# A change to a kernel

A Trainium2 kernel in raw Bass. Each change is traced through the code before it is run; then its result is given, and at the end why.

## The inputs

From the reference program:

~~~python
kernel_name = 'mk_perceiver_d2_seqx_r2_81bd69'
~~~

The reference program's inputs, by name, type and shape:

~~~text
x: float32 [4, 128, 512]
ctx_1024: float32 [4, 2048, 512]
mask_BxS2_bk0: bool [4, 2048]
L0_xattn_Wq: float32 [512, 512]
L0_xattn_bq: float32 [512]
L0_xattn_Wk: float32 [512, 512]
L0_xattn_bk: float32 [512]
L0_xattn_Wv: float32 [512, 512]
L0_xattn_bv: float32 [512]
L0_xattn_Wo: float32 [512, 512]
L0_xattn_bo: float32 [512]
L0_attn_mask: bool [1024, 1024]
L0_attn_Wq: float32 [512, 512]
L0_attn_bq: float32 [512]
L0_attn_Wk: float32 [512, 512]
L0_attn_bk: float32 [512]
L0_attn_Wv: float32 [512, 512]
L0_attn_bv: float32 [512]
L0_attn_Wo: float32 [512, 512]
L0_attn_bo: float32 [512]
L0_ffn_clip_x: float32 [1]
L0_ffn_clip_down: float32 [1]
L0_ffn_w_gate: float32 [1408, 512]
L0_ffn_w_up: float32 [1408, 512]
L0_ffn_w_down: float32 [512, 1408]
L1_xattn_ln_x_g: float32 [512]
L1_xattn_ln_x_b: float32 [512]
L1_xattn_ln_l_g: float32 [512]
L1_xattn_ln_l_b: float32 [512]
L1_xattn_Wq: float32 [512, 1024]
L1_xattn_Wkv: float32 [512, 2048]
L1_xattn_Wout: float32 [1024, 512]
L1_xattn_ln_o_g: float32 [512]
L1_xattn_ln_o_b: float32 [512]
L1_attn_W_qkv: float32 [1536, 512]
L1_attn_b_qkv: float32 [1536]
L1_ffn_w1: float32 [512, 2048]
L1_ffn_b1: float32 [2048]
L1_ffn_w2: float32 [2048, 512]
L1_ffn_b2: float32 [512]
~~~

## The kernel

This version passes the check below. Parts that the changes do not touch are left out, as marked.

~~~python
from contextlib import ExitStack
import concourse.bass as bass
from concourse import mybir
P = 128
B = 4
D = 512
KT = D // P
SKV = 2048
CH = 512
NCH = B * SKV // CH
H = 16
F0 = 1408
# ... lines 13 to 15 left out
BANK = 512
# ... lines 17 to 42 left out
    def sb(self, name, shape, dt=F32):
        return self.ctx.enter_context(self.nc.sbuf_tensor(f"{self.prefix}_{name}", shape, dt))
# ... lines 45 to 189 left out
def context_attention_0(nc, g, d):
    DH, HG, W = D // H, 4, 33
    UNITS = 8
# ... lines 193 to 195 left out
    with ExitStack() as ctx:
# ... lines 197 to 206 left out
        with ExitStack() as sub:
# ... lines 208 to 214 left out
            r = s.sb("r", [P, 4, 2 * BANK])
            p_hi, p_lo = s.sb("p_hi", [P, 4, 2 * BANK], F16), s.sb("p_lo", [P, 4, 2 * BANK], F16)
# ... lines 217 to 235 left out
            scores, neg_done, ln_done, exp_done = s.sem("scores"), s.sem("neg_done"), s.sem("ln_done"), s.sem("exp_done")
# ... lines 237 to 257 left out
            with nc.Block() as block:
# ... lines 259 to 323 left out
                def _(act):
# ... lines 325 to 338 left out
                    def below_zero(c, u):
# ... lines 340 to 347 left out
                        nc.scalar.activation(r[:, u % 4, :], r[:, u % 4, :], ACT.Exp, scale=-1.0)\
                            .then_inc(exp_done, 1)
# ... lines 350 to 374 left out
                def _(dve):
# ... lines 376 to 394 left out
                    def larger(c, u):
                        dve.wait_ge(exp_done, UNITS * c + u + 1)
# ... lines 397 to 449 left out
                def _(pe):
                    def project(c, n):
# ... lines 452 to 457 left out
                        elif n < 6:
# ... lines 459 to 462 left out
                        step = 0
                        for i, j in ((0, 0), (0, 1), (1, 0)):
                            for k in range(KT):
                                x = (c_hi, c_lo)[j][e]
                                if n < 4:
                                    mm = nc.tensor.matmul(out, wk[i][:, k, n * P:(n + 1) * P], x[:, k, :],
                                                          start=(step == 0), stop=(step == 11))
                                else:
                                    t = n - 4
                                    mm = nc.tensor.matmul(out, x[:, k, t * P:(t + 1) * P], wv[i][:, k, :],
                                                          start=(step == 0), stop=(step == 11))
                                step += 1
# ... lines 475 to 491 left out
                    def output(c, u):
# ... lines 493 to 498 left out
                        for h in range(8):
                            out = g.PS[:, O0 + half, h * W:(h + 1) * W]
                            for step, (p, v) in enumerate(((p_hi, v_hi), (p_lo, v_hi), (p_hi, v_lo))):
                                mm = nc.tensor.matmul(out, p[:, u % 4, h * P:(h + 1) * P],
                                                      v[e][:, t, 8 * half + h, :],
                                                      start=(u < 2 and h == 0 and step == 0),
                                                      stop=(u >= 6 and h == 7 and step == 2),
                                                      skip_group_check=True)
# ... lines 507 to 561 left out
def linear_attention_0(nc, g, d, qw):
    DH, HG, W = D // H, 4, 33
    with ExitStack() as ctx:
        m = Memory(nc, ctx, "l0")
        q, k, v = m.sb("q", [P, B, KT, HG * P]), m.sb("k", [P, KT, D]), m.sb("v", [P, B, H, W])
        with ExitStack() as sub:
# ... lines 568 to 574 left out
            product, neg_done, exp_done, pos_done, phi_done = s.sem("product"), s.sem("neg_done"), s.sem("exp_done"), s.sem("pos_done"), s.sem("phi_done")
# ... lines 576 to 582 left out
            with nc.Block() as block:
# ... lines 584 to 611 left out
                def _(act):
                    for n in range(2 * KT):
                        act.wait_ge(neg_done, n + 1)
                        nc.scalar.activation(ex[:, n, :], ex[:, n, :], ACT.Exp).then_inc(exp_done, 1)
                @block.vector
                def _(dve):
# ... lines 618 to 624 left out
                    def phi(n):
                        dve.wait_ge(pos_done, n + 1)
                        dve.wait_ge(exp_done, n + 1)
# ... lines 628 to 816 left out
def quantised_ffn_0(nc, g, d, qw):
    with ExitStack() as ctx:
# ... lines 819 to 849 left out
        ones, diag, sdb = m.sb("ones", [P, P]), m.sb("diag", [P, KT, P]), m.sb("sdb", [P, D])
        clip_exp, step, top_done, all_done = m.sem("clip_exp"), m.sem("step"), m.sem("top_done"), m.sem("all_done")
        zq_done, turned, copied_a, copied_v = m.sem("zq_done"), m.sem("turned"), m.sem("copied_a"), m.sem("copied_v")
        gates, ups, sil_done, h_done, hmax_done = m.sem("gates"), m.sem("ups"), m.sem("sil_done"), m.sem("h_done"), m.sem("hmax_done")
        ones_set, diag_done, spread, spread_out = m.sem("ones_set"), m.sem("diag_done"), m.sem("spread"), m.sem("spread_out")
        scale_done, hr_done, hc_done, hq_done = m.sem("scale_done"), m.sem("hr_done"), m.sem("hc_done"), m.sem("hq_done")
        downs, y_done, x_done = m.sem("downs"), m.sem("y_done"), m.sem("x_done")
        with nc.Block() as block:
            @block.gpsimd
            def _(pool):
                nc.gpsimd.memset(ones[:], 1.0).then_inc(ones_set, 1)
                hi, lo = g.next_weights[0]
                pool.wait_ge(diag_done, KT)
# ... lines 863 to 872 left out
            def _(act):
# ... lines 874 to 881 left out
                for i in range(FT0):
# ... lines 883 to 892 left out
                    elif i < 8:
# ... lines 894 to 903 left out
            def _(dve):
                count = [0]
                def one(ins):
                    ins.then_inc(step, 1)
                    count[0] += 1
                    dve.wait_ge(step, count[0])
                def act_scale(i):
# ... lines 911 to 914 left out
                    one(nc.vector.scalar_tensor_tensor(out=s_act[:, c], in0=g.PS[:, i, BANK - 1:BANK], scalar=1.0 / 127.0,
# ... lines 916 to 932 left out
                for k in range(KT):
                    nc.vector.tensor_scalar(diag[:, k, :], g.ident[:], sc["w_down"][:, k:k + 1], None, ALU.mult)\
                        .then_inc(diag_done, 1)
# ... lines 936 to 964 left out
            def _(pe):
                def over_partitions(i):
# ... lines 967 to 970 left out
                    nc.tensor.matmul(g.PS[:, i, BANK - 1:BANK], ones[0:1, :], peak[:, i:i + 1], start=True, stop=True)\
# ... lines 972 to 999 left out
                        pe.wait_ge(h_done, i - 3)
                    for k in range(KT):
                        mm = nc.tensor.matmul(g.PS[:, 4 + i % 4, :], q["w_up"][:, k, i * P:(i + 1) * P], zqT[:, k, :],
                                              start=(k == 0), stop=(k == KT - 1))
                    mm.then_inc(ups, 1)
                pe.wait_ge(ones_set, 1)
                pe.wait_ge(diag_done, KT)
                pe.wait_ge(sil_done, FT0)
                for k in range(KT):
                    mm = nc.tensor.matmul(g.PS[:, 3, k * P:(k + 1) * P], ones[:], diag[:, k, :], start=True, stop=True)
                mm.then_inc(spread, 1)
                for i in range(5):
                    if i >= 2:
                        pe.wait_ge(qw.copied, 2 * FT0 + i - 1)
                    qw.turn(g, pe, "w_down", i, (0, 2)[i % 2])
                over_partitions(1)
                for i in range(5, FT0):
                    if i >= 2:
                        pe.wait_ge(qw.copied, 2 * FT0 + i - 1)
                    qw.turn(g, pe, "w_down", i, (0, 2)[i % 2])
                pe.wait_ge(h_done, FT0)
                for b in range(B):
                    for i in range(FT0):
                        pe.wait_ge(hq_done, i + 1)
                        if b == 0:
                            pe.wait_ge(qw.copied, 2 * FT0 + i + 1)
                        mm = nc.tensor.matmul(g.PS[:, 4 + b, :], hq[:, i, b * P:(b + 1) * P], q["w_down"][:, i, :],
                                              start=(i == 0), stop=(i == FT0 - 1))
                    mm.then_inc(downs, 1)
def context_attention_1(nc, g, d):
    HF, DH, W = 2, 64, 65
    FT = H // HF
    NT = CH // P
    UNITS = 16
    GQ = 4
    RING, S0, O0 = 4, 4, 6
    NJ = NCH + 1
    TURN = UNITS - KT - 1
    SPREAD = (13, 5)
    RING_ORDER = []
    for j in range(NJ):
        for v in range(UNITS):
# ... lines 1042 to 1055 stand in the diff
    def side_of(v):
        return v % 2
    def tile_of(v):
        return (v % 8) // 2
    def group_of(v):
        return v // 8
    def batch_at(j, t):
        return batch_of(j - 1) if j >= 1 else t
    def diags_by(j, gp):
        return 2 * B + 2 * (j - 1) + gp + 1 if j >= 1 else B * (gp + 1)
    def sums_by(j, gp, side):
        return B * GQ + 4 * (j - 1) + 2 * gp + side + 1
    with ExitStack() as ctx:
        acc = Memory(nc, ctx, "a1").sb("acc", [P, B, H, W])
        weights_in = Memory(nc, ctx, "a1").sem("weights_in")
        wo, wqk = [g.next[:, 2 * i:2 * i + 2, :].rearrange("p i n -> p (i n)").bitcast(F32) for i in range(2)]
        wo, wqk = wo.rearrange("p (k n) -> p k n", k=FT), wqk.rearrange("p (k n) -> p k n", k=KT)
        loop = ctx.enter_context(ExitStack())
        m_ = Memory(nc, loop, "a1")
        q_hi, q_lo = m_.sb("q_hi", [P, B, FT, P], F16), m_.sb("q_lo", [P, B, FT, P], F16)
        top = m_.sb("top", [P, B, H])
        x_hi = [m_.sb(f"x_hi{i}", [P, KT, CH], F16) for i in range(2)]
        x_lo = [m_.sb(f"x_lo{i}", [P, KT, CH], F16) for i in range(2)]
        gx, bx, maskc = m_.sb("gx", [P, KT]), m_.sb("bx", [P, KT]), m_.sb("maskc", [P, NCH * NT])
        negones, ident2 = m_.sb("negones", [P, P], BF16), m_.sb("ident2", [P, DH], BF16)
        wk, wv = [[w[:].rearrange("p (k n) -> p k n", k=KT) for w in halves] for halves in g.next_weights]
        with ExitStack() as sub:
            s = Memory(nc, sub, "a1q")
            lT, wq, wq_in = s.sb("lT", [P, KT, D]), s.sb("wq", [P, KT, H * DH]), s.sem("wq_in")
            z, gl, bl = s.sb("z", [P, B, D]), s.sb("gl", [P, KT]), s.sb("bl", [P, KT])
            cols, mask8 = s.sb("cols", [P, 2, KT]), s.sb("mask8", [P, NCH * NT], U8)
            affine_in, cols_in, made = s.sem("affine_in"), s.sem("cols_in"), s.sem("made")
            layer_norm(nc, g, "a1in", g.x, z, lT, affine=(gl, bl), ready=(affine_in, 32), twice=True,
                       loads=[(gl[:], d["L1x_gl"], affine_in), (bl[:], d["L1x_bl"], affine_in),
                              (wq[:].rearrange("p k n -> p (k n)"), d["L1x_wq"], wq_in),
                              (cols[:, 0, :], d["L1x_gx"], cols_in), (cols[:, 1, :], d["L1x_bx"], cols_in),
                              (mask8[:], d["maskcol"], cols_in)])
            qf = s.sb("qf", [P, FT, D])
            product, q_done = s.sem("product"), s.sem("q_done")
            hi_done, lo_done, x_hi_done, x_lo_done = (s.sem("hi_done"), s.sem("lo_done"), s.sem("x_hi_done"),
                                                      s.sem("x_lo_done"))
            with nc.Block() as block:
# ... lines 1098 to 1101 left out
                def _(pe):
                    pe.wait_ge(wq_in, 16)
                    for f in range(FT):
# ... lines 1105 to 1108 left out
                    pe.wait_ge(hi_done, FT)
                    idle_matmuls(nc, g, 40)
                @block.scalar
                def _(act):
                    for f in range(FT):
# ... lines 1114 to 1119 left out
                @block.vector
                def _(dve):
                    nc.vector.memset(negones[:], -1.0).then_inc(made, 1)
                    nc.vector.tensor_tensor(ident2[:], g.identb[:, 0:DH], g.identb[:, DH:P], ALU.add).then_inc(made, 1)
                    dve.wait_ge(cols_in, 48)
                    nc.vector.tensor_scalar(gx[:], cols[:, 0, :], X_SCALE, None, ALU.mult).then_inc(made, 1)
                    nc.vector.tensor_scalar(bx[:], cols[:, 1, :], X_SCALE, None, ALU.mult).then_inc(made, 1)
                    nc.vector.tensor_scalar(maskc[:], mask8[:], -MASKED, MASKED, ALU.mult, ALU.add).then_inc(made, 1)
                    dve.wait_ge(x_hi_done, 1)
                    nc.vector.scalar_tensor_tensor(out=x_lo[0][:].rearrange("p k n -> p (k n)"),
                                                   in0=lT[:].rearrange("p k n -> p (k n)"), scalar=X_SCALE,
                                                   in1=x_hi[0][:].rearrange("p k n -> p (k n)"), op0=ALU.mult,
                                                   op1=ALU.subtract).then_inc(x_lo_done, 1)
                    for f in range(FT):
                        dve.wait_ge(hi_done, f + 1)
                        nc.vector.tensor_tensor(q_lo[:, :, f, :], qf[:, f, :].rearrange("p (b n) -> p b n", b=B),
                                                q_hi[:, :, f, :], ALU.subtract).then_inc(lo_done, 1)
        def mm_keys(out, e, f):
            step = 0
            for i, j in ((0, 0), (0, 1), (1, 0)):
                for k in range(KT):
                    mm = nc.tensor.matmul(out, wk[i][:, k, f * P:(f + 1) * P], (x_hi, x_lo)[j][e][:, k, :],
                                          start=(step == 0), stop=(step == 11))
                    step += 1
            return mm
        def mm_values(out, e, t, group):
            step = 0
            for i, j in ((0, 0), (0, 1), (1, 0)):
                for k in range(KT):
                    mm = nc.tensor.matmul(out, (x_hi, x_lo)[j][e][:, k, t * P:(t + 1) * P],
                                          wv[i][:, k, group * BANK:(group + 1) * BANK],
                                          start=(step == 0), stop=(step == 11))
                    step += 1
            return mm
        with ExitStack() as sub:
            s = Memory(nc, sub, "a1c")
            cf = s.sb("cf", [P, NT, D])
            mask8 = [s.sb(f"mask8{i}", [P, CH], U8) for i in range(2)]
            maskr = [s.sb(f"maskr{i}", [P, CH], BF16) for i in range(2)]
            junk = s.sb("junk", [P, CH], BF16)
            xf = s.sb("xf", [P, 2, CH])
            k_hi = [s.sb(f"k_hi{i}", [P, FT, CH], F16) for i in range(2)]
# ... lines 1162 to 1172 stand in the diff
            stats, mv, veps = s.sb("stats", [P, NT, 6]), s.sb("mv", [P, NT, 2]), s.sb("veps", [P, NT])
            lnv, y0, t1, t2, t3 = (s.sb(n, [P, NT]) for n in ("lnv", "y0", "t1", "t2", "t3"))
            rstd, nmr = s.sb("rstd", [P, NT]), s.sb("nmr", [P, NT])
            def half(h):
                return slice((h % 2) * DH, (h % 2 + 1) * DH)
            def build_diag(diagonal, tops, fs):
                n = fs.stop - fs.start
                return nc.vector.tensor_tensor(
                    diagonal[:, fs, :, :], ident2[:].unsqueeze(1).unsqueeze(1).to_broadcast([P, n, 2, DH]),
                    tops[:, :, fs].rearrange("p a f -> p f a").unsqueeze(3).to_broadcast([P, n, 2, DH]), ALU.mult)
            loaded, mask_in = s.sem("loaded"), [s.sem("mask_in0"), s.sem("mask_in1")]
            stats_done, aggr_done, var_done, ln_done, y0_done = (s.sem(n) for n in (
                "stats_done", "aggr_done", "var_done", "ln_done", "y0_done"))
            newton, z_done, turned, x_done, x_hi_done, x_lo_done = (s.sem(n) for n in (
                "newton", "z_done", "turned", "x_done", "x_hi_done", "x_lo_done"))
            k_product, k_hi_done, k_lo_done = s.sem("k_product"), s.sem("k_hi_done"), s.sem("k_lo_done")
            v_product, v_hi_done, v_lo_done = s.sem("v_product"), s.sem("v_hi_done"), s.sem("v_lo_done")
            plain, maskr_done, ctop_done = s.sem("plain"), s.sem("maskr_done"), s.sem("ctop_done")
            topb_done, drop_done, top_done, diag_done, alpha_done = (s.sem(n) for n in (
                "topb_done", "drop_done", "top_done", "diag_done", "alpha_done"))
            scores, exp_done, p_hi_done, p_lo_done = s.sem("scores"), s.sem("exp_done"), s.sem("p_hi_done"), s.sem("p_lo_done")
            outputs, scaled, acc_done = s.sem("outputs"), s.sem("scaled"), s.sem("acc_done")
            topx_in, side_done, ones_set = s.sem("topx_in"), s.sem("side_done"), s.sem("ones_set")
            spread, neg_done, based = s.sem("spread"), s.sem("neg_done"), s.sem("based")
            with nc.Block() as block:
                @block.sync
                def _(sp):
                    def load_context(c):
                        if c >= NCH:
                            return
                        if c >= 1:
                            sp.wait_ge(turned, 4 * c)
                        sp.dma_start(cf[:].rearrange("p t n -> p (t n)"), d["ctx"][c]).then_inc(loaded, 16)
                        if c >= 2:
                            sp.wait_ge(maskr_done, c - 1)
                        sp.dma_start(mask8[c % 2][:], d["maskrow"][c].broadcast_to([P, CH]))\
                            .then_inc(mask_in[c % 2], 16)
                    def tops(j, gp):
                        if j >= NJ:
                            return
                        fs = slice(4 * gp, 4 * gp + 4)
                        sp.wait_ge(topb_done, GQ * j + 2 * gp + 2)
                        if j >= 2:
                            sp.wait_ge(diag_done, diags_by(j - 1, gp))
# ... lines 1217 to 1225 left out
                    tops(0, 0)
                    load_context(1)
                    for j in range(NJ):
                        tops(j, 1)
                        tops(j + 1, 0)
                        load_context(j + 2)
                    sp.wait_ge(v_product, 8 * NJ)
                    sp.dma_start(wo, d["L1x_wo"].rearrange("p (k n) -> p k n", k=FT)).then_inc(weights_in, 16)
# ... lines 1234 to 1236 left out
                def _(pool):
# ... lines 1238 to 1261 left out
                    for j in range(NJ):
                        for v in range(UNITS):
                            pool.wait_ge(exp_done, UNITS * j + v + 1)
                            if j >= 1 or v >= 4:
                                pool.wait_ge(outputs, UNITS * j + v - 3)
                            nc.gpsimd.tensor_scalar(p_hi[:, v % 4, :], pf[:, v % 2, :], 1.0, 0.0, ALU.mult, ALU.add)\
# ... lines 1268 to 1275 left out
                def _(act):
# ... lines 1277 to 1282 left out
                    def evacuate(j, v):
                        e, n = j % 2, v // 2
                        if v % 2 == 0:
                            act.wait_ge(k_product, FT * j + n + 1)
# ... lines 1287 to 1291 left out
                            act.wait_ge(v_product, 8 * j + n + 1)
                            if j >= 2:
                                act.wait_ge(outputs, UNITS * (j - 1))
                            t, gp = n % NT, n // NT
                            nc.scalar.activation(v_hi[e][:, t, 8 * gp:8 * gp + 8, 0:DH],
                                                 g.PS[:, ring_bank("values", j, n), :].rearrange("p (h n) -> p h n", h=8),
                                                 ACT.Copy, scale=UNSCALE).then_inc(v_hi_done, 1)
                    def inverse_root(c):
                        act.wait_ge(var_done, c + 1)
                        nc.scalar.activation(lnv[:], veps[:], ACT.Ln).then_inc(ln_done, 1)
                        act.wait_ge(ln_done, c + 1)
                        nc.scalar.activation(y0[:], lnv[:], ACT.Exp, scale=-0.5).then_inc(y0_done, 1)
                    def shrink(j):
                        act.wait_ge(drop_done, GQ * j)
                        nc.scalar.activation(alpha[:, j % 2, :], drop[:, j % 2, :], ACT.Exp).then_inc(alpha_done, 1)
                    def probability(j, v):
                        act.wait_ge(scores, UNITS * j + v + 1)
                        if j >= 1 or v >= 2:
                            act.wait_ge(p_lo_done, UNITS * j + v - 1)
                        if j == 0:
                            nc.scalar.activation(pf[:, v % 2, :], g.PS[:, S0 + v % 2, :], ACT.Exp).then_inc(exp_done, 1)
                        else:
                            at = (j - 1) * NT + tile_of(v)
                            nc.scalar.activation(pf[:, v % 2, :], g.PS[:, S0 + v % 2, :], ACT.Exp,
                                                 bias=maskc[:, at:at + 1]).then_inc(exp_done, 1)
                    def keep_tops(j, gp):
                        for side in range(2):
                            act.wait_ge(spread, 4 * (j - 1) + 2 * gp + side + 1)
                            nc.scalar.copy(neg[:, gp, side, :], g.PS[:, ring_bank("tops", j, 2 * gp + side), :])\
                                .then_inc(neg_done, 1)
                    def base(j, v):
                        gp, side = group_of(v), side_of(v)
                        act.wait_ge(neg_done, 4 * (j - 1) + 2 * gp + side + 1)
                        act.wait_ge(exp_done, UNITS * j + v - 1)
                        nc.scalar.copy(g.PS[:, S0 + side, :], neg[:, gp, side, :]).then_inc(based, 1)
                    nc.scalar.preload_act_table_set(LN_EXP_SET)
                    inverse_root(0)
                    for v in range(UNITS):
                        evacuate(0, v)
                        if TURN <= v < TURN + KT:
                            context_f32(0, v - TURN)
                    for j in range(NJ):
# ... lines 1334 to 1349 stand in the diff
                            if j >= 1 and v == 5:
                                shrink(j)
                        if j + 1 < NJ:
                            evacuate(j + 1, UNITS - 1)
                @block.vector
                def _(dve):
                    def moments(c, t):
                        if t == 0:
                            dve.wait_ge(loaded, 16 * (c + 1))
                        if c >= 1:
                            dve.wait_ge(aggr_done, NT * (c - 1) + t + 1)
                        nc.vector.bn_stats(stats[:, t, :], cf[:, t, :]).then_inc(stats_done, 1)
                        if t < NT - 1:
                            return
                        for t in range(NT):
                            dve.wait_ge(stats_done, NT * c + t + 1)
                            if c >= 1:
                                dve.wait_ge(newton, 5 * c)
                            nc.vector.bn_aggr(mv[:, t, :], stats[:, t, :]).then_inc(aggr_done, 1)
                        dve.wait_ge(aggr_done, NT * (c + 1))
                        nc.vector.tensor_scalar(veps[:], mv[:, :, 1], EPS, None, ALU.add).then_inc(var_done, 1)
                    def newton_step(c):
                        dve.wait_ge(y0_done, c + 1)
                        if c >= 1:
                            dve.wait_ge(z_done, NT * c)
                        nc.vector.tensor_tensor(t1[:], veps[:], y0[:], ALU.mult).then_inc(newton, 1)
                        dve.wait_ge(newton, 5 * c + 1)
                        nc.vector.tensor_tensor(t2[:], t1[:], y0[:], ALU.mult).then_inc(newton, 1)
                        dve.wait_ge(newton, 5 * c + 2)
                        nc.vector.tensor_scalar(t3[:], t2[:], -0.5, 1.5, ALU.mult, ALU.add).then_inc(newton, 1)
                        dve.wait_ge(newton, 5 * c + 3)
                        nc.vector.tensor_tensor(rstd[:], y0[:], t3[:], ALU.mult).then_inc(newton, 1)
                        dve.wait_ge(newton, 5 * c + 4)
                        nc.vector.scalar_tensor_tensor(out=nmr[:], in0=mv[:, :, 0], scalar=-1.0, in1=rstd[:],
                                                       op0=ALU.mult, op1=ALU.mult).then_inc(newton, 1)
                    def context_lo(c, k):
                        dve.wait_ge(x_hi_done, KT * c + k + 1)
                        e = (c + 1) % 2
                        nc.vector.tensor_tensor(x_lo[e][:, k, :], xf[:, k % 2, :], x_hi[e][:, k, :], ALU.subtract)\
                            .then_inc(x_lo_done, 1)
                    def split_lo(j, v):
                        e, n = j % 2, v // 2
                        if v % 2 == 0:
                            dve.wait_ge(k_hi_done, FT * j + n + 1)
# ... lines 1394 to 1404 left out
                    def chunk_top(j, f):
# ... lines 1406 to 1408 left out
                        for h in (2 * f, 2 * f + 1):
                            dve.wait_ge(plain, H * j + h + 1)
                            bank = ring_bank("plain", j, h)
# ... lines 1412 to 1454 left out
                    def new_diag(j, gp):
                        fs = slice(4 * gp, 4 * gp + 4)
                        dve.wait_ge(topx_in, 64 * (2 * j + gp + 1))
                        if j == 0:
                            for b in range(B):
                                build_diag(diag0[b], topx0[:, :, b, :], fs).then_inc(diag_done, 1)
# ... lines 1461 to 1463 left out
                        build_diag(diag[j % 2], topx, fs).then_inc(diag_done, 1)
                    def p_low(j, v):
                        dve.wait_ge(p_hi_done, UNITS * j + v + 1)
                        nc.vector.tensor_tensor(p_lo[:, v % 4, :], pf[:, v % 2, :], p_hi[:, v % 4, :], ALU.subtract)\
# ... lines 1468 to 1505 left out
                    for j in range(NJ):
                        for v in range(UNITS):
                            if j + 1 < NJ and v >= 1:
# ... lines 1509 to 1519 left out
                            elif j >= 1:
                                p_low(j - 1, UNITS - 1)
                            if v == 0:
                                after_period(j, FT)
                            elif v % 2 == 0 and j + 1 < NJ:
# ... lines 1525 to 1527 left out
                            if v == 11 and j + 1 < NJ:
# ... lines 1529 to 1537 left out
                        if j + 1 < NJ:
# ... lines 1539 to 1543 left out
                def _(pe):
                    def freed(kind, j, n):
# ... lines 1546 to 1548 left out
                        kind, j, n = RING_ORDER[at]
                        if kind == "turn":
                            pe.wait_ge(x_done, KT * j + n + 1)
                        elif kind == "keys":
                            pe.wait_ge(k_lo_done, FT * j + n + 1)
                        elif kind == "values":
                            pe.wait_ge(v_lo_done, 8 * j + n + 1)
                        elif kind == "tops":
# ... lines 1557 to 1565 left out
                            mm = nc.tensor.transpose(g.PS[:, bank, t * P:(t + 1) * P],
                                                     cf[:, t, k * P:(k + 1) * P], g.ident[:])
                        mm.then_inc(turned, 1)
                    def plain_scores(j, f):
                        pe.wait_ge(k_hi_done, FT * j + f + 1)
                        for h in (2 * f, 2 * f + 1):
                            freed("plain", j, h)
                        if j == 0:
                            for b in range(B):
                                at = slice(b * P, (b + 1) * P)
                                for h in (2 * f, 2 * f + 1):
                                    mm = nc.tensor.matmul(g.PS[:, ring_bank("plain", 0, h), at], q_hi[half(h), b, f, :],
                                                          k_hi[0][half(h), f, at], start=True, stop=True)
                                    if b == B - 1:
                                        mm.then_inc(plain, 1)
                            return
                        for h in (2 * f, 2 * f + 1):
                            nc.tensor.matmul(g.PS[:, ring_bank("plain", j, h), :], q_hi[half(h), batch_at(j, 0), f, :],
                                             k_hi[j % 2][half(h), f, :], start=True, stop=True).then_inc(plain, 1)
                    def project(j, v):
                        e, n = j % 2, v // 2
                        if v == 0 and j >= 1:
                            pe.wait_ge(x_lo_done, KT * j)
                        if v % 2 == 0:
                            freed("keys", j, n)
                            mm_keys(g.PS[:, ring_bank("keys", j, n), :], e, n).then_inc(k_product, 1)
                        else:
                            freed("values", j, n)
                            mm_values(g.PS[:, ring_bank("values", j, n), :], e, n % NT, n // NT).then_inc(v_product, 1)
                        if TURN <= v < TURN + KT and j < NCH:
                            turn(j, v - TURN)
                    def spread_tops(j, gp):
                        pe.wait_ge(diag_done, diags_by(j, gp))
                        for side in range(2):
                            r = half(side)
                            freed("tops", j, 2 * gp + side)
                            nc.tensor.matmul(g.PS[:, ring_bank("tops", j, 2 * gp + side), :], negones[r, :],
                                             diag[j % 2][r, 4 * gp:4 * gp + 4, :, :].rearrange("p f a n -> p (f a n)"),
                                             start=True, stop=True).then_inc(spread, 1)
                    def score(j, v):
                        gp, t, e = group_of(v), tile_of(v), j % 2
# ... lines 1607 to 1621 stand in the diff
                        for i in range(4):
                            f = 4 * gp + i
                            for step, (k, q) in enumerate(((k_hi, q_hi), (k_hi, q_lo), (k_lo, q_hi))):
                                for side in range(2):
# ... lines 1626 to 1632 stand in the diff
                        t, gp, side = tile_of(v), group_of(v), side_of(v)
                        pe.wait_ge(v_lo_done, 8 * j + NT * gp + t + 1)
                        if j == 0:
                            first, last = True, True
                            if v >= 2:
                                pe.wait_ge(acc_done, v - 1)
                        else:
                            first, last = t == 0, t == NT - 1
                            if t == 0 and gp == 1:
                                pe.wait_ge(acc_done, sums_by(j, 0, side))
                            elif t == 0 and j >= 2:
                                pe.wait_ge(acc_done, sums_by(j - 1, 1, side))
                            elif t == 0:
                                pe.wait_ge(acc_done, B * GQ - 1 + side)
                        pe.wait_ge(p_lo_done, UNITS * j + v + 1)
                        for i in range(4):
                            h = 8 * gp + 2 * i + side
                            for step, (p, val) in enumerate(((p_hi, v_hi), (p_lo, v_hi), (p_hi, v_lo))):
                                mm = nc.tensor.matmul(g.PS[:, O0 + side, i * W:(i + 1) * W], p[:, v % 4, i * P:(i + 1) * P],
                                                      val[j % 2][:, t, h, :], start=(first and i == 0 and step == 0),
                                                      stop=(last and i == 3 and step == 2), skip_group_check=True)
                        mm.then_inc(outputs, 1)
                    LAG = 3
                    pe.wait_ge(ones_set, 4)
                    for v in range(UNITS):
                        if v % 2 == 0 and v >= 2:
                            plain_scores(0, v // 2 - 1)
                        project(0, v)
                    for j in range(NJ):
                        for v in range(UNITS):
                            if v % 2 == 0:
                                score(j, v)
                                if v == 0:
# ... lines 1666 to 1674 stand in the diff
                            elif j >= 1:
                                output(j - 1, UNITS - LAG + v)
                            if j + 1 < NJ:
                                project(j + 1, v)
                    for v in range(UNITS - LAG, UNITS):
                        output(NCH, v)
        loop.close()
        latents_tail(nc, g, d, acc, wo, wqk, weights_in)
def latents_tail(nc, g, d, acc, wo, wqk, weights_in):
    DHX, WX, FT = 64, 65, 8
    DH, HG, W = D // H, 4, 33
    N = B * KT
    RING = (5, 6, 7, 0, 1, 2)
    SCORES, TURNS, OUTS = (5, 6, 7), (3, 4), (0, 1, 2)
    with ExitStack() as ctx:
        s = Memory(nc, ctx, "lt")
        a, aT = s.sb("a", [P, B, H * DHX]), s.sb("aT", [P, FT, D])
        go, bo, bias, wv = s.sb("go", [P, D]), s.sb("bo", [P, D]), s.sb("bias", [P, 3 * D]), s.sb("wv", [P, KT, D])
        cs, sn = s.sb("cs", [P, DH // 2]), s.sb("sn", [P, DH // 2])
        rec, warm = s.sb("rec", [P, B, H]), s.sb("warm", [P, 1])
        o, z, zT = s.sb("o", [P, B, D]), s.sb("z", [P, 2, D]), s.sb("zT", [P, KT, D])
        ostats, omv, oveps = s.sb("ostats", [P, B, 6]), s.sb("omv", [P, B, 2]), s.sb("oveps", [P, B])
        ostd, orstd = s.sb("ostd", [P, B]), s.sb("orstd", [P, B])
        xstats, xmv, xveps = s.sb("xstats", [P, B, 6]), s.sb("xmv", [P, B, 2]), s.sb("xveps", [P, B])
        xstd, xrstd = s.sb("xstd", [P, B]), s.sb("xrstd", [P, B])
        raw, ta, tb = s.sb("raw", [P, 2, 2, D]), s.sb("ta", [P, 2, D]), s.sb("tb", [P, 2, D])
        rot, kd, v = s.sb("rot", [P, 2, 2, D]), s.sb("kd", [P, B, KT, HG * P]), s.sb("v", [P, B, H, W])
        top, srec = s.sb("top", [P, N, HG]), s.sb("srec", [P, B, H])
        p, pT = a[:, 0:2, :].rearrange("p b (i n) -> p (b i) n", i=2), a[:, 2:4, :].rearrange("p b (i n) -> p (b i) n", i=2)
        qT, y = aT[:, 0:KT, :], aT[:, KT:2 * KT, :].rearrange("p k (i n) -> p (k i) n", i=2)
        rows_in, wv_in, cleared, ones_set = (s.sem(n) for n in ("rows_in", "wv_in", "cleared", "ones_set"))
        rec_done, a_done, a_turned, aT_done = (s.sem(n) for n in ("rec_done", "a_done", "a_turned", "aT_done"))
        product, o_done, base_done = s.sem("product"), s.sem("o_done"), s.sem("base_done")
        ostats_done, omv_done, ovar_done, ostd_done, orstd_done, oz_done, og_done = (s.sem(n) for n in (
            "ostats_done", "omv_done", "ovar_done", "ostd_done", "orstd_done", "oz_done", "og_done"))
        x_done, xstats_done, xmv_done, xvar_done, xstd_done, xrstd_done, z_done = (s.sem(n) for n in (
            "x_done", "xstats_done", "xmv_done", "xvar_done", "xstd_done", "xrstd_done", "z_done"))
        z_turned, zT_done, projected, based = (s.sem(n) for n in ("z_turned", "zT_done", "projected", "based"))
        q_parts, k_parts, q_rot, k_rot = (s.sem(n) for n in ("q_parts", "k_parts", "q_rot", "k_rot"))
        q_turned, k_turned, q_out, k_out, warmed = (s.sem(n) for n in ("q_turned", "k_turned", "q_out", "k_out", "warmed"))
        scores, top_done, less_done, exp_done = (s.sem(n) for n in ("scores", "top_done", "less_done", "exp_done"))
# ... lines 1716 to 1736 left out
        with nc.Block() as block:
# ... lines 1738 to 1760 left out
            def _(pe):
# ... lines 1762 to 1770 left out
                def out_product(b):
# ... lines 1772 to 1776 left out
                    for k in range(FT):
                        mm = nc.tensor.matmul(g.PS[:, 3 + b % 2, :], aT[:, k, tokens(b)], wo[:, k, :],
                                              start=(k == 0), stop=(k == FT - 1))
# ... lines 1780 to 1825 left out
                def turn_p(n):
                    pe.wait_ge(exp_done, n + 1)
                    if n == 0:
                        pe.wait_ge(q_out, B)
                    elif n == 1:
# ... lines 1831 to 1837 left out
                def output(n):
# ... lines 1839 to 1842 left out
                    elif f % 2 == 0:
# ... lines 1844 to 1876 left out
            def _(act):
# ... lines 1878 to 1920 left out
                for n in range(N + 1):
                    if n < N:
                        act.wait_ge(less_done, n + 1)
                        nc.scalar.activation(p[:, n % 4, :], p[:, n % 4, :], ACT.Exp).then_inc(exp_done, 1)
# ... lines 1925 to 2172 left out
def program(nc, d, out):
    SPENT.clear()
    with ExitStack() as ctx:
# ... lines 2176 to 2178 left out
        g.PS = ctx.enter_context(nc.psum_tensor("PS", [P, 8, BANK], F32))
# ... lines 2180 to 2272 left out
~~~

## The check

Each version is built for the chip and then run in the instruction-level simulator with its race detector on. The run must end, and the outputs must be finite and agree with the reference within bounds. A version can fail by a data race, a semaphore race, a deadlock, NaN or inf, wrong values, a read of memory that it has not written, or a refusal by the build. The simulator fills memory that was never written with NaN and refuses most reads of bytes that still belong to an earlier tile. The race detector takes semaphore waits and drains, with what follows from them, as order. Queue order serves between TensorE's matmuls and transposes, except in the row-tile case below; on another engine it does not order a compute instruction's write after an earlier compute instruction's read, whatever the distance. It also counts as data races, when nothing orders them, two engines on one PSUM bank and 32-partition quadrant, reads included; two matmuls from different row tiles of one tiling mode into one bank and quadrant; and two Pool instructions in which different Q7 cores both read or both write the same 16 partitions, the cores being counted from each operand's start partition. A wait on an engine's compute instruction covers its earlier compute instructions. Most reads of SBUF or PSUM bytes last written under another tensor's name are refused, padding included.

## Change 1, to the kernel above

~~~diff
--- before.py
+++ after.py
@@ -1042,14 +1042,14 @@
             if v % 2 == 0 and (j >= 1 or v >= 2):
                 RING_ORDER.append(("plain", j if v else j - 1, v - 2 if v else H - 2))
                 RING_ORDER.append(("plain", j if v else j - 1, v - 1 if v else H - 1))
-            if j >= 1 and v == SPREAD[0]:
+            if 1 <= j < NCH and v == SPREAD[0]:
                 RING_ORDER += [("tops", j, 0), ("tops", j, 1)]
             if j >= 2 and v == SPREAD[1]:
                 RING_ORDER += [("tops", j - 1, 2), ("tops", j - 1, 3)]
             RING_ORDER.append(("values", j, v // 2) if v % 2 else ("keys", j, v // 2))
             if TURN <= v < TURN + KT and j < NCH:
                 RING_ORDER.append(("turn", j, v - TURN))
-    RING_ORDER += [("plain", NCH, H - 2), ("plain", NCH, H - 1), ("tops", NCH, 2), ("tops", NCH, 3)]
+    RING_ORDER += [("plain", NCH, H - 2), ("plain", NCH, H - 1)]
     PLACE = {use: n for n, use in enumerate(RING_ORDER)}
     def ring_bank(kind, j, n):
         return PLACE[(kind, j, n)] % RING
@@ -1162,11 +1162,13 @@
             k_lo = [s.sb(f"k_lo{i}", [P, FT, CH], F16) for i in range(2)]
             v_hi = [s.sb(f"v_hi{i}", [P, NT, H, W], F16) for i in range(2)]
             v_lo = [s.sb(f"v_lo{i}", [P, NT, H, W], F16) for i in range(2)]
-            pf, neg = s.sb("pf", [P, 2, BANK]), s.sb("neg", [P, 2, 2, BANK], BF16)
+            pf = s.sb("pf", [P, 2, BANK])
             p_hi, p_lo = s.sb("p_hi", [P, 4, BANK], F16), s.sb("p_lo", [P, 4, BANK], F16)
             diag = [s.sb(f"diag{i}", [P, FT, 2, DH], BF16) for i in range(2)]
             topb, topx = s.sb("topb", [P, 2, FT], BF16), s.sb("topx", [P, 2, FT], BF16)
-            diag0 = [s.sb(f"diag0{b}", [P, FT, 2, DH], BF16) for b in range(B)]
+            diag0b = s.sb("diags", [P, B, FT, 2, DH], BF16)
+            diag0 = [diag0b[:, b, :, :, :] for b in range(B)]
+            neg = diag0b[:, 0:2, :, :, :].rearrange("p g (s f) a n -> p g s (f a n)", s=2)
             topb0, topx0 = s.sb("topb0", [P, 2, B, FT], BF16), s.sb("topx0", [P, 2, B, FT], BF16)
             ctop0 = s.sb("ctop0", [P, B, H])
             ctop, drop, alpha = s.sb("ctop", [P, H]), s.sb("drop", [P, 2, H]), s.sb("alpha", [P, 2, H])
@@ -1334,16 +1336,16 @@
                         for v in range(UNITS):
                             if j + 1 < NJ and v >= 1:
                                 evacuate(j + 1, v - 1)
-                            if j + 1 < NJ and v == SPREAD[0]:
+                            if j + 1 < NCH and v == SPREAD[0]:
                                 keep_tops(j + 1, 0)
-                            if j >= 1 and v == SPREAD[1]:
+                            if 1 <= j < NCH and v == SPREAD[1]:
                                 keep_tops(j, 1)
                             if j + 1 < NCH and v > TURN:
                                 context_f32(j + 1, v - TURN - 1)
                             probability(j, v)
-                            if j + 1 < NJ and v >= UNITS - 2:
+                            if j + 1 < NCH and v >= UNITS - 2:
                                 base(j + 1, v + 2 - UNITS)
-                            elif j >= 1 and v < UNITS - 2:
+                            elif 1 <= j < NCH and v < UNITS - 2:
                                 base(j, v + 2)
                             if j + 1 < NCH and v == 8:
                                 inverse_root(j + 1)
@@ -1607,15 +1609,16 @@
                         if v % 8 == 0:
                             pe.wait_ge(k_lo_done, FT * j + 4 * gp + 4)
                         b = batch_at(j, t)
-                        if j == 0:
+                        if j in (0, NCH):
                             if v % 8 == 0:
-                                pe.wait_ge(diag_done, diags_by(0, gp))
-                            if v >= 2:
-                                pe.wait_ge(exp_done, v)
+                                pe.wait_ge(diag_done, diags_by(j, gp))
+                            if j >= 1 or v >= 2:
+                                pe.wait_ge(exp_done, UNITS * j + v)
+                            diagonal = diag0[t] if j == 0 else diag[e]
                             for side in range(2):
                                 r = half(side)
                                 nc.tensor.matmul(g.PS[:, S0 + side, :], negones[r, :],
-                                                 diag0[t][r, 4 * gp:4 * gp + 4, :, :].rearrange("p f a n -> p (f a n)"),
+                                                 diagonal[r, 4 * gp:4 * gp + 4, :, :].rearrange("p f a n -> p (f a n)"),
                                                  start=True, stop=False)
                         else:
                             pe.wait_ge(based, UNITS * (j - 1) + v + 2)
@@ -1626,7 +1629,7 @@
                                     r = half(side)
                                     mm = nc.tensor.matmul(g.PS[:, S0 + side, i * P:(i + 1) * P],
                                                           k[e][r, f, t * P:(t + 1) * P], q[r, b, f, :], start=False,
-                                                          stop=(step == 2 and i == 3), skip_group_check=(j >= 1))
+                                                          stop=(step == 2 and i == 3), skip_group_check=(1 <= j < NCH))
                                     if step == 2 and i == 3:
                                         mm.then_inc(scores, 1)
                     def output(j, v):
@@ -1666,9 +1669,9 @@
                                     plain_scores(j, FT - 1)
                                 elif j + 1 < NJ:
                                     plain_scores(j + 1, v // 2 - 1)
-                            if j + 1 < NJ and v == SPREAD[0]:
+                            if j + 1 < NCH and v == SPREAD[0]:
                                 spread_tops(j + 1, 0)
-                            if j >= 1 and v == SPREAD[1]:
+                            if 1 <= j < NCH and v == SPREAD[1]:
                                 spread_tops(j, 1)
                             if v >= LAG:
                                 output(j, v - LAG)
~~~

### Trace

1. Hunks in order.
- RING_ORDER: the entries `("tops", 16, 0..3)` go (NCH = 4·2048/512 = 16, NJ = 17). Ring banks 0 to 3 shift from j = 16, v = 13 on.
- Buffers: `neg` becomes a view of `diag0b` ("diags", BF16). `diag0[b]` are views of the same tensor.
- ACT loop: `keep_tops(16, ·)` and `base(16, ·)` go, with their `neg_done` and `based` increments.
- `score`: j = 16 takes the matmul seed from `diag[e]`, with waits on `diag_done` and `exp_done`. Banks 4 and 5.
- `skip_group_check` is now False at j = 16.
- PE loop: `spread_tops(16, ·)` goes, with four `spread` increments.

2. Does PE issue order still match RING_ORDER? PE outer j corresponds to ring row j+1. `if j + 1 < NCH and v == SPREAD[0]` gives tops(1..15, 0), and the ring has `1 <= j < NCH`, so the same set. `1 <= j < NCH and v == SPREAD[1]` gives tops(1..15, 1). The ring's `j >= 2` row adds tops(j-1) for j = 2..16, that is 1..15. They agree, and the tail is only plain(16, 14) and plain(16, 15).

3. Can the shifted ring stall? Near the end it is P10 P11 K6 V6 P12 P13 K7 V7 P14 P15. P12 now follows P10 in its bank, where it followed K6. P12 is issued at outer 15, v = 14, and P10 at v = 12. Its reader is `chunk_top(16, 5)` on DVE, whose exact call place is in left-out lines. The pattern equals P8 after P6 at v = 10 in the same row, which has no turns or tops between. P14 still follows P12. Every bank lookup in the printed code goes through `ring_bank`, so readers follow. `freed` works from `RING_ORDER[at]`; its first lines are left out. The printed lines show no cycle.

4. Is the aliased storage legal? `diag0b` is [128, 4, 8, 2, 64] BF16, 1024 elements per b. `neg` takes b = 0..1; `(s f)` with s = 2 gives f = 4, and f·a·n = 4·2·64 = 512 = BANK. So `neg[:, gp, side, :]` is 512 contiguous elements of `diag0[gp]`, rows f = 4·side to 4·side+3. Everything carries one tensor name, so no byte is read under a foreign name. Space falls by 4 KiB per partition.

5. Does `keep_tops(1, 0)` overwrite a diagonal still needed? It writes all of `diag0[0]`. PE reads `diag0[t]` with t = (v % 8)//2, so `diag0[0]` is read at v = 0 and v = 8, `diag0[1]` at 2 and 10, `diag0[2]` at 4 and 12, `diag0[3]` at 6 and 14. ACT's write sits at j = 0, v = 13, behind `act.wait_ge(spread, 4 * (j - 1) + 2 * gp + side + 1)`, value 1 then 2. PE issues those spread matmuls at v = 13, after score(0, 8) and score(0, 12). A wait on a PE matmul covers its earlier ones, so the read at v = 8 is ordered. Score(0, 14), still to come, reads only `diag0[2+1]`, outside `neg`.

6. And `diag0[1]`? `keep_tops(1, 1)` runs at j = 1, v = 5 behind `spread` 3 and 4, well after score(0, 10). No hazard.

7. DVE wrote those bytes too. Write against write: `new_diag(0, 1)` brings `diag_done` to 8, PE waits for `diags_by(0, 1)` = 8 at v = 8, and then PE's `spread` reaches ACT. That chain orders DVE's writes before ACT's. Base reads of `neg` follow `neg_done` as before. Overwriting `neg[:, 0]` at chunk j+1 follows `spread`, which PE issues after scores that waited on `based`, so the ACT read before ACT write is ordered through PE as well.

8. ACT base trips. j = 0, v = 14, 15: base(1, 0), base(1, 1). j = 15, v = 0..13: base(15, 2..15) by the elif. j = 15, v = 14: 16 < 16 is false and v < 14 is false, so nothing. PE waits on `based` up to 16·14 + 14 + 2 = 240; total bases are 15·16 = 240. Met.

9. Score at j = 16. v = 0: `diags_by(16, 0)` = 8 + 30 + 1 = 39, and `exp_done` 256, which is probability(15, 15). v = 8: `diag_done` 40, total 8 + 2·16 = 40. v = 2: `exp_done` 258, which is (16, 1). Each start matmul on banks 4 and 5 therefore comes after both ACT reads of the previous pair. No ACT base write targets them now.

10. Could the `exp_done` wait lock? exp(15, 15) needs `scores` 256 (score(15, 14)) and `p_lo_done` 254, p_low(15, 13). Pool for that unit needs `outputs` 250, output(15, 9), issued at PE v = 12. For v = 4 of j = 16: exp(16, 3) needs p_low(16, 1), whose Pool step needs `outputs` 254, output(15, 13), issued at v = 0. In general it needs an output issued four units earlier. v = 14: exp(16, 13), p_low(16, 11), outputs 264, output(16, 7), issued at v = 10. Closed.

11. Does `diag_done` 39 or 40 depend on later PE work? The old code had PE wait for 39 at outer 15, v = 13, and for 40 at outer 16, v = 5, both earlier than now. So DVE's path to them needs no PE instruction behind the new waits. The last plain(16, 14..15) is still issued at v = 0, after score(16, 0), which needs only 39.

12. Is `diag[0]` intact for chunk 16? Its writer is `build_diag(diag[j % 2], topx, fs)` at j = 16 and nothing follows. Its previous reader, spread_tops(14), is still present. The guard in `new_diag` is in left-out lines 1461 to 1463; any wait for chunk 14's or 15's spreads is met, since `spread` totals 60.

13. Are the values the same? The seed matmul gives -tops at column (f, a, n): one nonzero BF16 term per output, which `neg` held exactly in BF16. By the Trainium skill's PSUM page, the start matmul clears the bank's bits, overwrites 512 columns and sets them, so the following `start=False` products add. `maskc` still enters as bias because `probability` tests j == 0 only. Group of heads 4gp + i matches `4 * gp:4 * gp + 4`.

14. Row tiles: side 0 uses partitions 0 to 63 into bank 4, side 1 uses 64 to 127 into bank 5, seed and products alike, so no bank mixes row tiles. The group check sees start, then stop at i = 3, as in chunk 0.

15. Waits lost with `keep_tops(16, ·)`: `shrink(16)` has its own `drop_done` 64, and evacuations have `k_product` and `v_product`. Nothing printed waits for `neg_done` above 60 outside freed tops, and no tops(16) remains.

16. Weighing: no fault is found. The riskiest new access is ACT's write of `neg[:, 0]` over `diag0[0]`, closed by the `spread` wait in `keep_tops`. The remaining doubt lies in left-out DVE and `freed` lines. The forecast is a pass.

Verdict before the run: it passes the check (chance of passing: 88 in 100).

### Result

The version passed the check.

## Why change 1 passed

A near version deadlocked:

~~~text
DeadlockException: Deadlock detected!
simulate(): machine quiescent with 5 timeline(s) still parked — deadlock:
  Core 0: ACT is stuck at I-13184 (EventSemaphore, just before kernel.py:1326): a1c_neg_done (Sem159) is 0 and must be >= 1. Nothing found on this core adds to it.
  Core 0: PE is stuck at I-20142 (EventSemaphore, just before kernel.py:1579): a1c_neg_done (Sem159) is 0 and must be >= 1. Nothing found on this core adds to it.
[cut]
~~~

From that version to this one (the hunks that bear on the fault; 6 others are left out):

~~~diff
--- before.py
+++ after.py
@@ -1335,10 +1337,14 @@
                             if j + 1 < NJ and v >= 1:
                                 evacuate(j + 1, v - 1)
+                            if j + 1 < NCH and v == SPREAD[0]:
+                                keep_tops(j + 1, 0)
+                            if 1 <= j < NCH and v == SPREAD[1]:
+                                keep_tops(j, 1)
                             if j + 1 < NCH and v > TURN:
                                 context_f32(j + 1, v - TURN - 1)
                             probability(j, v)
-                            if j + 1 < NJ and v >= UNITS - 2:
+                            if j + 1 < NCH and v >= UNITS - 2:
                                 base(j + 1, v + 2 - UNITS)
-                            elif j >= 1 and v < UNITS - 2:
+                            elif 1 <= j < NCH and v < UNITS - 2:
                                 base(j, v + 2)
                             if j + 1 < NCH and v == 8:
~~~

The easiest place to break is the trimming itself: every `neg_done` wait kept for chunks 1 to 15 needs its `keep_tops` call. `keep_tops(j + 1, 0)` under `j + 1 < NCH` and `keep_tops(j, 1)` under `1 <= j < NCH` give 15 · 4 = 60 increments. The last `base`, for chunk 15, waits for 4 · 14 + 2 + 1 + 1 = 60. Chunk 16 needs none, since its seed is a matmul from `diag[e]`.

The near version lacks both calls. `base(1, 0)` waits for 4 · 0 + 0 + 0 + 1 = 1, which matches the message: ACT needs `a1c_neg_done` at 1, it is 0, and nothing adds to it. PE waits for the same value, likely in `freed` for a ring bank last used by a tops entry; that branch is left out.

The calls bring the second risk, ACT writing `neg` over `diag0[0]` and `diag0[1]`. `act.wait_ge(spread, 4 * (j - 1) + 2 * gp + side + 1)` closes it: PE issues those spread matmuls after `score(0, 8)` and `score(0, 10)`, the last readers. The check's rule that a wait on an engine's compute instruction covers its earlier compute instructions decides this.

The trace in hindsight. The forecast was right. Step 5 decided the aliasing, with steps 6 and 7; steps 8 and 15 counted `based` at 240 and `neg_done` at 60, the count that the near version leaves at 0. Steps 9 to 11 closed the new `exp_done` and `diag_done` waits. Steps 3, 12 and 15 leaned partly on left-out lines of `freed`, the DVE loop and `new_diag`; the pass settles those doubts for the simulator. Nothing here was run on a chip.

To carry over. When a last chunk is taken out of a seed-and-copy path and the copy buffer is laid over an earlier one, count the copy's increments against every wait kept for the other chunks. Then check that the copy's own wait follows the last read of the old contents.
